# A change to a kernel

A Trainium2 kernel in raw Bass. Each change is traced through the code before it is run; then its result is given, and at the end why.

## The inputs

From the reference program:

~~~python
kernel_name = 'mk_conv_attn_hybrid_d2_conv_nchw512_r4_4478a4'
~~~

The reference program's inputs, by name, type and shape:

~~~text
x: float32 [2, 128, 16, 16]
L0_conv_log_A: float32 [16]
L0_conv_dt_w: float32 [16]
L0_conv_dt_b: float32 []
L0_conv_ln_w: float32 [16, 16]
L0_conv_ln_b: float32 [16, 16]
L1_attn_w_qkv: float32 [384, 128]
L1_attn_w_out: float32 [128, 128]
L1_attn_b_out: float32 [128]
~~~

## The kernel

This version passes the check below. Parts that the changes do not touch are left out, as marked.

~~~python
import math
from contextlib import ExitStack
import concourse.bass as bass
from concourse import mybir
F32 = mybir.dt.float32
F16 = mybir.dt.float16
BF16 = mybir.dt.bfloat16
U32 = mybir.dt.uint32
ALU = mybir.AluOpType
ACT = mybir.ActivationFunctionType
AX_X = mybir.AxisListType.X
P = 128
B, C, HW = 2, 128, 256
D = 16
HALVES = HW // P
NT = B * HALVES
ROWS = P // D
GROUP = C // 32
HEADS, HD = 8, 16
PAIRS = HEADS // 2
HG = 4
NG = B * HEADS // HG
VW = 32
EPS = 1e-5
DECAY = -math.log(0.9)
LO, SA, OUT_LO, SHL, SHR = 16, 24, 32, 39, 40
WIN = 4
HOT_N = SHR + 1 - LO
LN_EXP_SET = 6
WARM_Z, WARM_SCAN = 3, 9
SHIFTS_BEFORE_SUMS, SUMS_BEFORE_SHIFTS = (2, 3, 4, 4), (0, 0, 1, 2)
SHIFT_UNIT = 256.0
def conv_attn_ffn(nc, x, log_A, dt_w, dt_b, ln_w, ln_b, w_qkv, w_out, b_out, out):
    with ExitStack() as ctx:
        def sb(name, shape, dt=F32):
            return ctx.enter_context(nc.sbuf_tensor(name, shape, dt))
        def sem(name):
            return ctx.enter_context(nc.semaphore(name))
        x_sb = sb("x_sb", [P, B, HW])
        wqkv_sb = sb("wqkv_sb", [P, 3, P])
# ... lines 41 to 47 left out
        woutT = sb("woutT", [P, 2, P])
        pcol = sb("pcol", [P, 5])
        dtw_blocks = sb("dtw_blocks", [P, ROWS])
        exp_loga = sb("exp_loga", [P, D])
        ident = sb("ident", [P, P])
        ident16 = sb("ident16", [P, P], F16)
        group_avg = sb("group_avg", [P, P])
        row_mask = sb("row_mask", [P, ROWS])
        qmk = sb("qmk", [P, HW], F16)
        ones_v = sb("ones_v", [P, VW])
        win_w = sb("win_w", [P, D])
        iota_i = sb("iota_i", [P, D])
        cst = sb("cst", [P, B, 6])
        cmv = sb("cmv", [P, B, 3])
        gmv = sb("gmv", [P, B, 3])
        negvar = sb("negvar", [P, B])
        rs_in = sb("rs_in", [P, 2, B])
        rs_ln = sb("rs_ln", [P, 2, B])
        rs = sb("rs", [P, 2, B])
# ... lines 67 to 83 left out
        tln = sb("tln", [P, NT])
        trs = sb("trs", [P, NT])
        xt = sb("xt", [P, NT, C])
        xtT = sb("xtT", [P, NT * P])
        q_parts = sb("q_parts", [P, NT, HEADS, 2, 2, HD], F16)
        k_parts = sb("k_parts", [P, NT, HEADS, 2, 2, HD], F16)
        qT = sb("qT", [P, HEADS, NT * P], F16)
        kT = sb("kT", [P, HEADS, NT * P], F16)
        v_aug = sb("v_aug", [P, NT, HEADS, VW])
        negmax = sb("negmax", [P, NG, HG, HALVES])
        mparts = sb("mparts", [P, NG, HALVES, HG, VW], F16)
        probs = sb("probs", [P, B * HEADS, HALVES, HW])
        ln_sum = sb("ln_sum", [P, NG, HW])
        rsum = sb("rsum", [P, NG, HW])
        oT = sb("oT", [P, NG, HW])
        t2 = sb("t2", [P, NT, C])
        fst = sb("fst", [P, NT, 6])
        fmv = sb("fmv", [P, NT, 2])
        fln = sb("fln", [P, NT])
        frs = sb("frs", [P, NT])
        xf = sb("xf", [P, NT, C])
        t3 = sb("t3", [P, NT, C])
        cold = sb("cold", [P, NT, HOT_N])
# ... lines 107 to 123 left out
        ps = ctx.enter_context(nc.psum_tensor("ps", [P, 8, 512], F32))
# ... lines 125 to 127 left out
        pcol_ps = ps[:, 5, 0:5]
        z_ps = ps[:, 7, 32:32 + NT * ROWS]
        xtT_ps = ps[:, 0:2, 0:HW]
        qkv_ps = ps[:, 2:6, :]
        qT_ps = [ps[:, 0, :].bitcast(F16), ps[:, 6, :].bitcast(F16)]
        kT_ps = [ps[:, 1, :].bitcast(F16), ps[:, 6, :].bitcast(F16)]
        s1_ps = [ps[:, 0, :], ps[:, 1, :]]
        s2_ps = [ps[:, 2:4, :], ps[:, 4:6, :]]
        woutT_ps = ps[:, 7, 0:2 * P]
        mT_ps = ps[:, 7, 0:HW // 2].bitcast(F16)
        pv_ps, sum_ps = ps[:, 6, 0:HW], ps[:, 7, HW:2 * HW]
        proj_ps, y_ps = ps[:, 0:2, 0:HW], ps[:, 4:6, 0:HW]
        s_x = [sem(f"x{b}_in") for b in range(B)]
        s_wqkv, s_wout, s_params, s_bc = sem("wqkv_in"), sem("wout_in"), sem("params_in"), sem("bc_in")
        s_ident, s_gavg, s_consts, s_pad = sem("ident"), sem("gavg"), sem("consts"), sem("pads")
        s_pool = sem("pool_step")
        s_dve = sem("dve_step")
        s_act = sem("act_step")
        s_gst, s_gps, s_rsin, s_rs = sem("gstats"), sem("gavg_done"), sem("rs_in"), sem("rs_ready")
        s_y0c, s_xh, s_y0 = sem("y0_coefs"), sem("xh_ready"), sem("y0_ready")
        s_xhT, s_y0T, s_pcolT, s_wTp = sem("xhT_done"), sem("y0T_done"), sem("pcolT_done"), sem("wT_done")
# ... lines 149 to 152 left out
        s_abs = sem("abs_ready")
        s_spl, s_spa, s_dec, s_aT = sem("softplus_ln"), sem("softplus_a"), sem("decay_ready"), sem("aT_done")
        s_t1, s_tmv, s_trs, s_xt = sem("t1_ready"), sem("tvar_ready"), sem("trs_ready"), sem("xt_ready")
        s_xtTp, s_xtT, s_qkv = sem("xtT_done"), sem("xtT_ready"), sem("qkv_done")
        s_hi, s_v, s_lo = sem("hi_ready"), sem("v_ready"), sem("lo_ready")
        s_qTp, s_kTp, s_even, s_odd = sem("qT_done"), sem("kT_done"), sem("even_stacks"), sem("odd_stacks")
        s_s1, s_max, s_mp, s_mT = sem("s1_done"), sem("max_ready"), sem("mparts_ready"), sem("mT_done")
        s_mre, s_mro = sem("even_shifts"), sem("odd_shifts")
        s_s2, s_exp, s_pv, s_oT = sem("s2_done"), sem("exp_done"), sem("pv_done"), sem("oT_ready")
        s_sum, s_lns, s_rsum = sem("sums_done"), sem("ln_sum_ready"), sem("rsum_ready")
        s_wpad, s_wo, s_woT = sem("wout_padded"), sem("woutT_done"), sem("woutT_ready")
        s_proj, s_t2 = sem("proj_done"), sem("t2_ready")
        s_t1b, s_fmv, s_frs, s_t3 = sem("t1b_ready"), sem("fvar_ready"), sem("frs_ready"), sem("t3_ready")
        s_yT, s_y0s, s_y1, s_out = sem("yT_done"), sem("y0s_ready"), sem("y1s_ready"), sem("out_done")
        block = ctx.enter_context(nc.Block())
        def twice(v):
            return v.rearrange("p (h d) -> p h d", d=HD).unsqueeze(2).broadcast_to([P, HEADS, 2, HD])
        def tiles(b):
            return range(HALVES * b, HALVES * (b + 1))
        @block.sync
        def _(sp):
            xv = x.rearrange("b c h w -> c b (h w)")
            for b in range(B):
                sp.dma_start(x_sb[:, b, :], xv[:, b, :]).then_inc(s_x[b], 16)
            sp.dma_start(wqkv_sb[:], w_qkv.rearrange("(k p) h -> p k h", p=P)).then_inc(s_wqkv, 16)
            sp.dma_start(wout_sb[:], w_out).then_inc(s_wout, 16)
            yv = out.rearrange("b c h w -> c b (h w)")
            for b in range(B):
                sp.wait_ge((s_y0s, s_y1)[b], 1)
                sp.dma_start(yv[:, b, :], y_sb[:, b, :]).then_inc(s_out, 16)
            sp.wait_ge(s_out, 16 * B)
        @block.gpsimd
        def _(pool):
            given = {}
            def link(ins, s=s_pool):
                given[s] = given.get(s, 0) + 1
                ins.then_inc(s, 1)
                pool.wait_ge(s, given[s])
            link(pool.memset(ident[:], 0.0))
            link(pool.memset(group_avg[:], 1.0 / GROUP))
# ... lines 193 to 202 left out
            link(pool.affine_select(out=row_mask[:], in_=row_mask[:], compare_op=ALU.is_ge, fill=0.0, base=D - 1,
                               pattern=[[D, ROWS]], channel_multiplier=-1), s_gavg)
            pool.wait_ge(s_ident, 1)
            link(pool.tensor_copy(ident16[:], ident[:]), s_consts)
            qv, kv = (m[:].rearrange("p (g a e) t -> p g a e t", a=2, e=2) for m in (qT, kT))
            for e in range(2):
                free = slice(P // 2 * (1 - e), P // 2 * (2 - e))
                link(pool.memset(kT[:].rearrange("p (a e) t -> p a e t", e=2)[free, :, e, :], 0.0))
                for a in range(2):
                    row = P // 2 * (1 - e) + VW * a
                    link(pool.memset(kv[row:row + 2, :, a, e, :], SHIFT_UNIT), s_pad)
                link(pool.memset(qT[:].rearrange("p (a e) t -> p a e t", e=2)[free, :, e, :], 0.0), s_pad)
            link(pool.memset(v_aug[:], 0.0), s_pad)
            link(pool.memset(mparts[:], 0.0), s_pad)
            link(pool.iota(qmk[:], pattern=[[1, HW]], base=0, channel_multiplier=-1,
                           allow_small_or_imprecise_dtypes=True))
            link(pool.tensor_scalar(qmk[:], qmk[:], 0.0, 0.0, ALU.max, ALU.add), s_consts)
            link(pool.memset(wout_pad[:], 0.0))
            pool.wait_ge(s_wout, 16)
            pool.tensor_copy(wout_pad[:].rearrange("p g j w -> p (g j) w")[:, :, 0:HD],
                             wout_sb[:].rearrange("p (h d) -> p h d", d=HD)).then_inc(s_wpad, 1)
            link(pool.memset(ones_v[:], 1.0), s_consts)
            link(pool.iota(iota_i[:], pattern=[[1, D]], base=0, channel_multiplier=0,
                      allow_small_or_imprecise_dtypes=True), s_consts)
            link(pool.iota(win_w[:], pattern=[[1, D]], base=1 << 23, channel_multiplier=0,
                      allow_small_or_imprecise_dtypes=True), s_consts)
            pool.wait_ge(s_bc, 48)
            for b in range(B):
                pool.wait_ge(s_t1, b + 1)
                for t in tiles(b):
                    pool.tensor_tensor(t1b[:, t, :], t1[:, t, :], bout_bc[:], ALU.add).then_inc(s_t1b, 1)
        @block.scalar
        def _(act):
# ... lines 236 to 241 left out
            act.dma_start(params[4:5, :].rearrange("p (r d) -> p r d", d=D),
                          dt_w.rearrange("(a r d) -> a r d", a=1, r=1).broadcast_to([1, ROWS, D])).then_inc(s_params, 16)
            act.dma_start(loga_bc[:], log_A.rearrange("(a d) -> a d", a=1).broadcast_to([P, D])).then_inc(s_bc, 16)
            act.dma_start(dtb_bc[:], dt_b.broadcast_to([P, 1])).then_inc(s_bc, 16)
            act.dma_start(bout_bc[:], b_out.rearrange("(a d) -> a d", a=1).broadcast_to([P, P])).then_inc(s_bc, 16)
            steps = [0]
            def link(ins):
                steps[0] += 1
                ins.then_inc(s_act, 1)
                act.wait_ge(s_act, steps[0])
            act.wait_ge(s_rsin, 1)
            link(act.activation(rs_ln[:], rs_in[:], ACT.Ln))
            act.activation(rs[:], rs_ln[:], ACT.Exp, scale=-0.5).then_inc(s_rs, 1)
            act.wait_ge(s_y0c, 2)
            def y0_part(b):
                act.activation(y0[:, b, :], x_sb[:, b, :], ACT.Identity, bias=neg_ms[:, b:b + 1],
                               scale=one_s[:, b:b + 1]).then_inc(s_y0, 1)
            y0_part(0)
            act.wait_ge(s_pcol, 1)
            act.wait_ge(s_xhT, 2)
            for h in range(HALVES):
                act.activation(xn[:, HALVES + h, :], xhT_ps[:, 1, P * h:P * (h + 1)], ACT.Identity,
                               bias=pcol[:, 2 + h:3 + h], scale=pcol[:, h:h + 1]).then_inc(s_xna, 1)
            y0_part(1)
            act.wait_ge(s_bc, 48)
            act.activation(exp_loga[:], loga_bc[:], ACT.Exp).then_inc(s_ela, 1)
            act.wait_ge(s_z, 1)
            act.activation(sp_abs[:], z_ps, ACT.Abs, bias=dtb_bc[:]).then_inc(s_abs, 1)
            act.wait_ge(s_abs, 1)
            link(act.activation(sp_exp[:], sp_abs[:], ACT.Exp, scale=-1.0))
            act.activation(sp_ln[:], sp_exp[:], ACT.Ln, bias=1.0).then_inc(s_spl, 1)
            for b in range(B):
                act.wait_ge(s_spa, b + 1)
                act.activation(decay[:, b, :, :], sp_a[:, D * b:D * (b + 1)].unsqueeze(2).broadcast_to([P, D, D]),
                               ACT.Exp, scale=-1.0).then_inc(s_dec, 1)
            act.wait_ge(s_wTp, 1)
            act.mul(wT[:, 0, :], w_ps[:, 0:P], 1.0 / (math.sqrt(HD) * DECAY)).then_inc(s_wT, 1)
            act.copy(wT[:, 1:3, :], w_ps[:, P:3 * P].rearrange("p (k h) -> p k h", k=2)).then_inc(s_wT, 1)
            for b in range(B):
# ... lines 281 to 284 left out
            def high_parts(t):
                act.wait_ge(s_qkv, t + 1)
                act.copy(q_parts[:, t, :, 0, :, :], twice(qkv_ps[:, t, 0:P])).then_inc(s_hi, 1)
                act.copy(k_parts[:, t, :, :, 0, :], twice(qkv_ps[:, t, P:2 * P])).then_inc(s_hi, 1)
            def v_part(t):
                act.wait_ge(s_lo, 2 * t + 2)
                if t == 0:
                    act.wait_ge(s_pad, 7)
                act.copy(v_aug[:, t, :, 0:HD],
                         qkv_ps[:, t, 2 * P:3 * P].rearrange("p (h d) -> p h d", d=HD)).then_inc(s_v, 1)
            def even_stacks(b):
                for src, dst, s_done in ((qT_ps, qT, s_qTp), (kT_ps, kT, s_kTp)):
                    act.wait_ge(s_done, b + 1)
                    act.copy(dst[:].rearrange("p (a e) t -> p a e t", e=2)[0:P // 2, :, 0, HW * b:HW * (b + 1)],
                             src[b][0:P // 2, :].rearrange("p (a t) -> p a t", a=PAIRS)).then_inc(s_even, 1)
            def even_shifts(g):
                act.wait_ge(s_mT, g + 1)
                act.copy(qT[:].rearrange("p (a e) t -> p a e t", e=2)[P // 2:P, 2 * (g % 2):2 * (g % 2) + 2, 0,
                                                                      HW * (g // 2):HW * (g // 2 + 1)],
                         mT_ps[P // 2:P, :].unsqueeze(1).broadcast_to([P // 2, 2, HW])).then_inc(s_mre, 1)
            high_parts(0)
            high_parts(1)
# ... lines 307 to 312 left out
            act.copy(woutT[:].rearrange("p g c -> p (g c)"), woutT_ps).then_inc(s_woT, 1)
            v_part(2)
            v_part(3)
            even_stacks(1)
            def token_scale(b):
                act.wait_ge(s_fmv, 2 * b + 2)
                link(act.activation(fln[:, 2 * b:2 * b + 2], fmv[:, 2 * b:2 * b + 2, 1], ACT.Ln, bias=EPS))
                act.activation(frs[:, 2 * b:2 * b + 2], fln[:, 2 * b:2 * b + 2], ACT.Exp, scale=-0.5)\
                   .then_inc(s_frs, 1)
            def invert(g):
                act.wait_ge(s_sum, g + 1)
                act.activation(ln_sum[:, g, :], sum_ps, ACT.Ln).then_inc(s_lns, 1)
                act.wait_ge(s_lns, g + 1)
                act.activation(rsum[:, g, :], ln_sum[:, g, :], ACT.Exp, scale=-1.0).then_inc(s_rsum, 1)
            for c in range(B * HEADS // 2):
                if c % 2 == 0:
                    even_shifts(c // 2)
                act.wait_ge(s_s2, c + 1)
                act.activation(probs[:, 2 * c:2 * c + 2, :, :].rearrange("p h k q -> p (h k q)"),
                               s2_ps[c % 2].rearrange("p a n -> p (a n)"), ACT.Exp, scale=DECAY)\
                   .then_inc(s_exp, 1)
                if c in (3, 5):
                    invert(c // 2 - 1)
            invert(2)
            token_scale(0)
            invert(3)
            token_scale(1)
            act.wait_ge(s_yT, B)
            act.copy(y_sb[:, 1, :], y_ps[:, 1, :]).then_inc(s_y1, 1)
        @block.vector
        def _(dve):
            steps = [0]
            def link(*many):
                for ins in many:
                    steps[0] += 1
                    ins.then_inc(s_dve, 1)
                dve.wait_ge(s_dve, steps[0])
# ... lines 350 to 354 left out
            for b in range(B):
                dve.scalar_tensor_tensor(cmv[:, b, 2:3], cmv[:, b, 0:1], cmv[:, b, 0:1], cmv[:, b, 1:2],
                                         ALU.mult, ALU.add).then_inc(s_gst, 1)
            dve.wait_ge(s_gps, 1)
            link(dve.tensor_copy(gmv[:], g_ps))
# ... lines 360 to 367 left out
            dve.wait_ge(s_gavg, 2)
            dve.tensor_scalar(dtw_blocks[:], row_mask[:], pcol[:, 4:5], None, ALU.mult).then_inc(s_dtw, 1)
            dve.wait_ge(s_rs, 1)
            for b in range(B):
                dve.tensor_scalar(xh[:, b, :], x_sb[:, b, :], cmv[:, b, 0:1], rs[:, 1, b:b + 1],
                                  ALU.subtract, ALU.mult).then_inc(s_xh, 1)
                if b == 0:
                    dve.tensor_scalar(one_s[:], rs[:, 0, :], 1.0, None, ALU.add).then_inc(s_y0c, 1)
                    dve.scalar_tensor_tensor(neg_ms[:], gmv[:, :, 0], -1.0, rs[:, 0, :], ALU.mult, ALU.mult)\
                       .then_inc(s_y0c, 1)
            dve.wait_ge(s_xhT, 1)
            for h in range(HALVES):
                dve.tensor_scalar(xn[:, h, :], xhT_ps[:, 0, P * h:P * (h + 1)], pcol[:, h:h + 1], pcol[:, 2 + h:3 + h],
                                  ALU.mult, ALU.add).then_inc(s_xnv, 1)
            dve.wait_ge(s_abs, 1)
            dve.wait_ge(s_bc, 48)
# ... lines 384 to 390 left out
            for b in range(B):
# ... lines 392 to 396 left out
                for t in tiles(b):
                    dve.tensor_tensor_scan(hs[:, t, :], aT_ps[:, b, P * (t % 2):P * (t % 2 + 1)], xn[:, t, :], 0.0,
                                           ALU.mult, ALU.add).then_inc(s_scan, 1)
            for b in range(B):
                dve.wait_ge(s_y0T, b + 1)
# ... lines 402 to 411 left out
            for t in range(NT):
                dve.wait_ge(s_trs, t // 2 + 1)
                dve.wait_ge(s_tmv, t + 1)
                dve.tensor_scalar(xt[:, t, :], t1[:, t, :], tmv[:, t, 0:1], trs[:, t:t + 1],
                                  ALU.subtract, ALU.mult).then_inc(s_xt, 1)
            for b in range(B):
                dve.wait_ge(s_xtTp, b + 1)
                dve.tensor_copy(xtT[:, HW * b:HW * (b + 1)], xtT_ps[:, b, :]).then_inc(s_xtT, 1)
            def low_parts(t):
                dve.wait_ge(s_hi, 2 * t + 2)
                dve.tensor_tensor(q_parts[:, t, :, 1, :, :], twice(qkv_ps[:, t, 0:P]), q_parts[:, t, :, 0, :, :],
                                  ALU.subtract).then_inc(s_lo, 1)
                dve.tensor_tensor(k_parts[:, t, :, :, 1, :], twice(qkv_ps[:, t, P:2 * P]), k_parts[:, t, :, :, 0, :],
                                  ALU.subtract).then_inc(s_lo, 1)
            def odd_stacks(b):
                for src, dst, s_done in ((qT_ps, qT, s_qTp), (kT_ps, kT, s_kTp)):
                    if b == 1 and dst is kT:
                        largest(5)
                    dve.wait_ge(s_done, b + 1)
                    dve.tensor_copy(dst[:].rearrange("p (a e) t -> p a e t", e=2)[P // 2:P, :, 1, HW * b:HW * (b + 1)],
                                    src[b][P // 2:P, :].rearrange("p (a t) -> p a t", a=PAIRS)).then_inc(s_odd, 1)
            def odd_shifts(g):
                dve.wait_ge(s_mT, g + 1)
                dve.tensor_copy(qT[:].rearrange("p (a e) t -> p a e t", e=2)[0:P // 2, 2 * (g % 2):2 * (g % 2) + 2, 1,
                                                                             HW * (g // 2):HW * (g // 2 + 1)],
                                mT_ps[0:P // 2, :].unsqueeze(1).broadcast_to([P // 2, 2, HW])).then_inc(s_mro, 1)
            def normalise(g):
                dve.wait_ge(s_rsum, g + 1)
                dve.wait_ge(s_pv, g + 1)
                dve.tensor_tensor(oT[:, g, :], pv_ps, rsum[:, g, :], ALU.mult).then_inc(s_oT, 1)
            def residual(b):
                dve.wait_ge(s_proj, b + 1)
                dve.wait_ge(s_t1b, 2 * b + 2)
                dve.tensor_tensor(t2[:, 2 * b:2 * b + 2, :], proj_ps[:, b, :].rearrange("p (t c) -> p t c", c=C),
                                  t1b[:, 2 * b:2 * b + 2, :], ALU.add).then_inc(s_t2, 1)
                dve.wait_ge(s_t2, b + 1)
                link(*[dve.bn_stats(fst[:, t, :], t2[:, t, :]) for t in tiles(b)])
                for t in tiles(b):
                    dve.bn_aggr(fmv[:, t, :], fst[:, t, :]).then_inc(s_fmv, 1)
            def token_norm(b):
                dve.wait_ge(s_frs, b + 1)
                dve.wait_ge(s_fmv, 2 * b + 2)
                link(*[dve.tensor_scalar(xf[:, t, :], t2[:, t, :], fmv[:, t, 0:1], frs[:, t:t + 1],
                                         ALU.subtract, ALU.mult) for t in tiles(b)])
            def table():
                link(dve.tensor_scalar(cold[:], xf[:, :, LO:LO + HOT_N], 0.5, 16.0, ALU.is_le, ALU.mult),
                     dve.tensor_scalar(mark[:], xf[:, :, 0], 0.5, None, ALU.is_gt),
                     dve.tensor_scalar(is_shl[:], xf[:, :, SHL], 0.5, None, ALU.is_gt),
                     dve.tensor_scalar(either[:], xf[:, :, SHR], 0.5, None, ALU.is_gt))
                for k in range(3):
                    dve.tensor_tensor(cand[:, :, k, :], cold[:, :, WIN * k:WIN * k + D],
                                      win_w[:].unsqueeze(1).broadcast_to([P, NT, D]), ALU.add).then_inc(s_dve, 1)
                steps[0] += 3
                link(dve.tensor_tensor(either[:], is_shl[:], either[:], ALU.max))
                link(dve.tensor_reduce(first[:], cand[:], AX_X, ALU.min),
                     dve.tensor_tensor(either[:], either[:], mark[:], ALU.mult),
                     dve.tensor_scalar(sgn[:], is_shl[:], 2.0, -1.0, ALU.mult, ALU.add))
                link(dve.tensor_scalar(idx[:], first[:].bitcast(U32), 15, None, ALU.bitwise_and))
                link(dve.tensor_tensor(amt0[:], idx[:, :, 2], sgn[:], ALU.mult),
                     dve.scalar_tensor_tensor(val[:], idx[:, :, 1], 16.0, idx[:, :, 0], ALU.mult, ALU.add))
                link(dve.tensor_scalar(amt[:], amt0[:], 16.0, None, ALU.add),
                     dve.tensor_scalar(off[:], either[:], -32.0, 32.0, ALU.mult, ALU.add))
                link(dve.tensor_tensor(shifted[:], val[:], amt[:], ALU.logical_shift_left),
                     dve.tensor_tensor(t3[:], t2[:], xf[:], ALU.add))
                link(*[dve.tensor_scalar(nib[:, :, k], shifted[:], 16 + 4 * k, 15, ALU.logical_shift_right,
                                         ALU.bitwise_and) for k in range(2)])
                link(dve.tensor_tensor(nib_on[:], nib[:], off[:].unsqueeze(2).broadcast_to([P, NT, 2]), ALU.add))
                link(dve.tensor_tensor(eq[:], iota_i[:].unsqueeze(1).unsqueeze(1).broadcast_to([P, NT, 2, D]),
                                       nib_on[:].unsqueeze(3).broadcast_to([P, NT, 2, D]), ALU.is_equal))
                for k in range(2):
                    window = t3[:, :, OUT_LO + WIN * k:OUT_LO + WIN * k + D]
                    ins = dve.scalar_tensor_tensor(window, eq[:, :, k, :], 2.0, window, ALU.mult, ALU.add)
                    if k == 0:
                        link(ins)
                    else:
                        ins.then_inc(s_t3, 1)
            def largest(h):
                g = h // HG
                dve.wait_ge(s_s1, h + 1)
                dve.tensor_reduce(negmax[:, g, h % HG, :], s1_ps[h % 2].rearrange("p (q k) -> p q k", q=HALVES),
                                  AX_X, ALU.max, negate=True).then_inc(s_max, 1)
                if h % HG == HG - 1:
                    dve.wait_ge(s_max, h + 1)
                    if g == 0:
                        dve.wait_ge(s_pad, 8)
                    nm = negmax[:, g, :, :].rearrange("p (a e) t -> p t e a", e=2)
                    parts = [mparts[:, g, :, :, i].rearrange("p t (e a) -> p t e a", e=2) for i in range(2)]
                    link(*[dve.tensor_scalar(parts[0][:, :, 1 - e, :], nm[:, :, e, :], 1 / SHIFT_UNIT, None, ALU.mult)
                           for e in range(2)])
                    for e in range(2):
                        dve.scalar_tensor_tensor(parts[1][:, :, 1 - e, :], nm[:, :, e, :], 1 / SHIFT_UNIT,
                                                 parts[0][:, :, 1 - e, :], ALU.mult, ALU.subtract).then_inc(s_mp, 1)
            low_parts(0)
            low_parts(1)
            odd_stacks(0)
            largest(0)
            largest(1)
            low_parts(2)
            largest(2)
            low_parts(3)
            largest(3)
            largest(4)
            odd_shifts(0)
            odd_stacks(1)
            largest(6)
            largest(7)
            for h in range(8, B * HEADS):
                largest(h)
                if h % HG == 0:
                    odd_shifts(h // HG - 1)
                if h == 12:
                    normalise(0)
            odd_shifts(NG - 1)
            normalise(1)
            residual(0)
            normalise(2)
            token_norm(0)
            normalise(3)
            residual(1)
            token_norm(1)
            dve.wait_ge(s_consts, 5)
            table()
            dve.wait_ge(s_yT, 1)
            dve.tensor_copy(y_sb[:, 0, :], y_ps[:, 0, :]).then_inc(s_y0s, 1)
        @block.tensor
        def _(pe):
            pe.wait_ge(s_gavg, 2)
            pe.wait_ge(s_gst, B)
            pe.matmul(g_ps, group_avg[:], cmv[:], start=True, stop=True).then_inc(s_gps, 1)
            pe.wait_ge(s_ident, 1)
# ... lines 542 to 544 left out
            for k in range(3):
                last = pe.transpose(w_ps[:, P * k:P * (k + 1)], wqkv_sb[:, k, :], ident[:])
            last.then_inc(s_wTp, 1)
            def keep_warm(n):
                for _ in range(n):
                    pe.matmul(ps[:, 0, :], warm[:, 0:P], warm[:], start=True, stop=True)
            for b in range(B):
                pe.wait_ge(s_xh, b + 1)
                for h in range(HALVES):
                    last = pe.transpose(xhT_ps[:, b, P * h:P * (h + 1)], xh[:, b, P * h:P * (h + 1)],
                                        ident[:])
                last.then_inc(s_xhT, 1)
            for b in range(B):
                pe.wait_ge(s_y0, b + 1)
                for h in range(HALVES):
                    last = pe.transpose(y0T_ps[:, b, P * h:P * (h + 1)], y0[:, b, P * h:P * (h + 1)],
                                        ident[:])
                last.then_inc(s_y0T, 1)
            pe.wait_ge(s_dtw, 1)
            for t in range(NT):
# ... lines 565 to 568 left out
                last = pe.matmul(z_ps[:, ROWS * t:ROWS * (t + 1)], xn[:, t, :], dtw_blocks[:], start=True, stop=True)
            last.then_inc(s_z, 1)
            pe.wait_ge(s_warm, 1)
            keep_warm(WARM_Z)
            for t in range(NT):
# ... lines 574 to 577 left out
                if t % 2 == 1:
                    last.then_inc(s_aT, 1)
            keep_warm(WARM_SCAN)
            for b in range(B):
                for t in tiles(b):
                    pe.wait_ge(s_xt, t + 1)
                    last = pe.transpose(xtT_ps[:, b, P * (t % 2):P * (t % 2 + 1)], xt[:, t, :], ident[:])
                last.then_inc(s_xtTp, 1)
            pe.wait_ge(s_wT, 2)
            pe.wait_ge(s_t1, B)
# ... lines 588 to 592 left out
            for g in range(2):
                last = pe.transpose(woutT_ps[:, P * g:P * (g + 1)], wout_pad[:, g, :, :].rearrange("p j w -> p (j w)"),
                                    ident[:])
            last.then_inc(s_wo, 1)
            pe.wait_ge(s_consts, 1)
            def q_and_k(b):
                for o, s_done, dst in ((0, s_qTp, qT_ps[b]), (1, s_kTp, kT_ps[b])):
                    if b == 1 and o == 1:
                        scores_by_query(6)
                        pe.wait_ge(s_even, 2 * b + 1)
                        pe.wait_ge(s_odd, 2 * b + 1)
                    for t in tiles(b):
                        pe.wait_ge(s_lo, 2 * t + 1 + o)
                        for a in range(PAIRS):
                            src = (k_parts if o else q_parts)[:, t, 2 * a:2 * a + 2, :, :, :]
                            last = pe.transpose(dst[:, HW * a + P * (t % 2):HW * a + P * (t % 2 + 1)],
                                                src.rearrange("p h i j d -> p (h i j d)"), ident16[:])
                    last.then_inc(s_done, 1)
            def scores_by_query(h):
                b, e = h // HEADS, h % HEADS
                if e == 0:
                    pe.wait_ge(s_even, 2 * b + 2)
                    pe.wait_ge(s_odd, 2 * b + 2)
                if h == 0:
                    pe.wait_ge(s_pad, 6)
                if h >= 2:
                    pe.wait_ge(s_max, h - 1)
                for t in range(HALVES):
                    last = pe.matmul(s1_ps[h % 2][:, HW * t:HW * (t + 1)],
                                     qT[:, e, HW * b + P * t:HW * b + P * (t + 1)],
                                     kT[:, e, HW * b:HW * (b + 1)], start=True, stop=True)
                last.then_inc(s_s1, 1)
            def shift_rows(g):
                pe.wait_ge(s_mp, 2 * g + 2)
                if g == 0:
                    pe.wait_ge(s_woT, 1)
                else:
                    pe.wait_ge(s_mre, g)
                    pe.wait_ge(s_mro, g)
                    if SUMS_BEFORE_SHIFTS[g]:
                        pe.wait_ge(s_lns, SUMS_BEFORE_SHIFTS[g])
                for t in range(HALVES):
                    last = pe.transpose(mT_ps[:, P * t:P * (t + 1)],
                                        mparts[:, g, t, :, :].rearrange("p h w -> p (h w)"), ident16[:])
                last.then_inc(s_mT, 1)
            def scores_by_key(c):
                g = c // 2
                pe.wait_ge(s_mre, g + 1)
                pe.wait_ge(s_mro, g + 1)
                if c >= 2:
                    pe.wait_ge(s_exp, c - 1)
                if c < B:
                    pe.wait_ge(s_lo, 2 * HALVES * (c + 1))
                    pe.wait_ge(s_v, HALVES * (c + 1))
                    pe.wait_ge(s_consts, 2)
                for i in range(2):
                    h = 2 * c + i
                    b, e = h // HEADS, h % HEADS
                    for t in range(HALVES):
                        dst = s2_ps[c % 2][:, i, HW * t:HW * (t + 1)]
                        pe.matmul(dst, kT[:, e, HW * b + P * t:HW * b + P * (t + 1)], qT[:, e, HW * b:HW * (b + 1)],
                                  start=True, stop=False)
                        last = pe.matmul(dst[:, P * t:HW], ident16[:], qmk[:, 0:HW - P * t], start=False, stop=True)
                last.then_inc(s_s2, 1)
            def values(g):
                b = g // 2
                if g > 0:
                    pe.wait_ge(s_oT, g)
                for t in range(HALVES):
                    for j in range(HG):
                        last = pe.matmul(pv_ps[VW * j:VW * (j + 1), :],
                                         v_aug[:, 2 * b + t, HG * (g % 2) + j, :], probs[:, HG * g + j, t, :],
                                         start=(t == 0), stop=(t == HALVES - 1))
                last.then_inc(s_pv, 1)
            def sums(g):
                if g == 0:
                    pe.wait_ge(s_consts, 3)
                    pe.wait_ge(s_odd, 2 * B)
                pe.wait_ge(s_exp, 2 * g + 2)
                if g > 0:
                    pe.wait_ge(s_lns, g)
                shifts = SHIFTS_BEFORE_SUMS[g]
                pe.wait_ge(s_mre, shifts)
                pe.wait_ge(s_mro, shifts)
                for t in range(HALVES):
                    for j in range(HG):
                        last = pe.matmul(sum_ps[VW * j:VW * (j + 1), :], ones_v[:], probs[:, HG * g + j, t, :],
                                         start=(t == 0), stop=(t == HALVES - 1))
                last.then_inc(s_sum, 1)
            def project(b):
                pe.wait_ge(s_oT, 2 * b + 2)
                pe.wait_ge(s_max, B * HEADS)
                for t in range(HALVES):
                    for g in range(2):
                        last = pe.matmul(proj_ps[:, b, P * t:P * (t + 1)], oT[:, 2 * b + g, P * t:P * (t + 1)],
                                         woutT[:, g, :], start=(g == 0), stop=(g == 1))
                last.then_inc(s_proj, 1)
            def output():
                pe.wait_ge(s_t3, 1)
                pe.wait_ge(s_exp, B * HEADS // 2)
                for b in range(B):
                    for t in range(HALVES):
                        last = pe.transpose(y_ps[:, b, P * t:P * (t + 1)], t3[:, 2 * b + t, :], ident[:])
                    last.then_inc(s_yT, 1)
            q_and_k(0)
            for h in range(5):
                scores_by_query(h)
            shift_rows(0)
            scores_by_query(5)
            q_and_k(1)
            scores_by_key(0)
            scores_by_query(7)
            scores_by_key(1)
            for h in range(8, B * HEADS):
                scores_by_query(h)
                if h % HG == 0:
                    shift_rows(h // HG - 1)
                if h % 2 == 1:
                    scores_by_key((h - 5) // 2)
                if h == 10:
                    sums(0)
                if h == 11:
                    values(0)
                if h == 14:
                    sums(1)
            values(1)
            shift_rows(3)
            scores_by_key(6)
            sums(2)
            scores_by_key(7)
            project(0)
            values(2)
            sums(3)
            values(3)
            project(1)
            output()
_INS = ["x", "L0_conv_log_A", "L0_conv_dt_w", "L0_conv_dt_b", "L0_conv_ln_w", "L0_conv_ln_b",
        "L1_attn_w_qkv", "L1_attn_w_out", "L1_attn_b_out"]
_OUTS = [((2, 128, 16, 16), "float32")]
def kernel(**inputs):
    import numpy as _np
    import concourse.bacc as _bacc
# ... lines 735 to 738 left out
    for name in _INS:
# ... lines 740 to 743 left out
        args.append(nc.dram_tensor(f"in_{name}_dram", a.shape, _mybir.dt.from_np(a.dtype), kind="ExternalInput").ap())
    for i, (shape, dtype) in enumerate(_OUTS):
        dt = _mybir.dt.from_np(_np.dtype(dtype))
        args.append(nc.dram_tensor(f"out_{i}_dram", shape, dt, kind="ExternalOutput").ap())
# ... lines 748 to 751 left out
~~~

## The check

Each version is built for the chip and then run in the instruction-level simulator with its race detector on. The run must end, and the outputs must be finite and agree with the reference within bounds. A version can fail by a data race, a semaphore race, a deadlock, NaN or inf, wrong values, a read of memory that it has not written, or a refusal by the build. The simulator fills memory that was never written with NaN and refuses most reads of bytes that still belong to an earlier tile. The race detector takes semaphore waits and drains, with what follows from them, as order. Queue order serves between TensorE's matmuls and transposes, except in the row-tile case below; on another engine it does not order a compute instruction's write after an earlier compute instruction's read, whatever the distance. It also counts as data races, when nothing orders them, two engines on one PSUM bank and 32-partition quadrant, reads included; two matmuls from different row tiles of one tiling mode into one bank and quadrant; and two Pool instructions in which different Q7 cores both read or both write the same 16 partitions, the cores being counted from each operand's start partition. A wait on an engine's compute instruction covers its earlier compute instructions. Most reads of SBUF or PSUM bytes last written under another tensor's name are refused, padding included.

## Change 1, to the kernel above

~~~diff
--- before.py
+++ after.py
@@ -28,7 +28,6 @@
 HOT_N = SHR + 1 - LO
 LN_EXP_SET = 6
 WARM_Z, WARM_SCAN = 3, 9
-SHIFTS_BEFORE_SUMS, SUMS_BEFORE_SHIFTS = (2, 3, 4, 4), (0, 0, 1, 2)
 SHIFT_UNIT = 256.0
 def conv_attn_ffn(nc, x, log_A, dt_w, dt_b, ln_w, ln_b, w_qkv, w_out, b_out, out):
     with ExitStack() as ctx:
@@ -54,7 +53,6 @@
         group_avg = sb("group_avg", [P, P])
         row_mask = sb("row_mask", [P, ROWS])
         qmk = sb("qmk", [P, HW], F16)
-        ones_v = sb("ones_v", [P, VW])
         win_w = sb("win_w", [P, D])
         iota_i = sb("iota_i", [P, D])
         cst = sb("cst", [P, B, 6])
@@ -90,11 +88,12 @@
         qT = sb("qT", [P, HEADS, NT * P], F16)
         kT = sb("kT", [P, HEADS, NT * P], F16)
         v_aug = sb("v_aug", [P, NT, HEADS, VW])
-        negmax = sb("negmax", [P, NG, HG, HALVES])
+        negmax = sb("negmax", [P, NG, HALVES, HG])
         mparts = sb("mparts", [P, NG, HALVES, HG, VW], F16)
         probs = sb("probs", [P, B * HEADS, HALVES, HW])
-        ln_sum = sb("ln_sum", [P, NG, HW])
-        rsum = sb("rsum", [P, NG, HW])
+        pvq = sb("pvq", [P, NG, HW // VW, VW])
+        rsum = sb("rsum", [P, NG, HW // VW])
+        on = sb("on", [P, NG, HW // VW, VW])
         oT = sb("oT", [P, NG, HW])
         t2 = sb("t2", [P, NT, C])
         fst = sb("fst", [P, NT, 6])
@@ -135,7 +134,7 @@
         s2_ps = [ps[:, 2:4, :], ps[:, 4:6, :]]
         woutT_ps = ps[:, 7, 0:2 * P]
         mT_ps = ps[:, 7, 0:HW // 2].bitcast(F16)
-        pv_ps, sum_ps = ps[:, 6, 0:HW], ps[:, 7, HW:2 * HW]
+        pv_ps = ps[:, 6, 0:HW]
         proj_ps, y_ps = ps[:, 0:2, 0:HW], ps[:, 4:6, 0:HW]
         s_x = [sem(f"x{b}_in") for b in range(B)]
         s_wqkv, s_wout, s_params, s_bc = sem("wqkv_in"), sem("wout_in"), sem("params_in"), sem("bc_in")
@@ -159,7 +158,7 @@
         s_s1, s_max, s_mp, s_mT = sem("s1_done"), sem("max_ready"), sem("mparts_ready"), sem("mT_done")
         s_mre, s_mro = sem("even_shifts"), sem("odd_shifts")
         s_s2, s_exp, s_pv, s_oT = sem("s2_done"), sem("exp_done"), sem("pv_done"), sem("oT_ready")
-        s_sum, s_lns, s_rsum = sem("sums_done"), sem("ln_sum_ready"), sem("rsum_ready")
+        s_pvq, s_rsum, s_on = sem("pvq_ready"), sem("rsum_ready"), sem("on_ready")
         s_wpad, s_wo, s_woT = sem("wout_padded"), sem("woutT_done"), sem("woutT_ready")
         s_proj, s_t2 = sem("proj_done"), sem("t2_ready")
         s_t1b, s_fmv, s_frs, s_t3 = sem("t1b_ready"), sem("fvar_ready"), sem("frs_ready"), sem("t3_ready")
@@ -212,7 +211,8 @@
                     row = P // 2 * (1 - e) + VW * a
                     link(pool.memset(kv[row:row + 2, :, a, e, :], SHIFT_UNIT), s_pad)
                 link(pool.memset(qT[:].rearrange("p (a e) t -> p a e t", e=2)[free, :, e, :], 0.0), s_pad)
-            link(pool.memset(v_aug[:], 0.0), s_pad)
+            link(pool.memset(v_aug[:], 0.0))
+            link(pool.memset(v_aug[:, :, :, HD:HD + 1], 1.0), s_pad)
             link(pool.memset(mparts[:], 0.0), s_pad)
             link(pool.iota(qmk[:], pattern=[[1, HW]], base=0, channel_multiplier=-1,
                            allow_small_or_imprecise_dtypes=True))
@@ -221,7 +221,6 @@
             pool.wait_ge(s_wout, 16)
             pool.tensor_copy(wout_pad[:].rearrange("p g j w -> p (g j) w")[:, :, 0:HD],
                              wout_sb[:].rearrange("p (h d) -> p h d", d=HD)).then_inc(s_wpad, 1)
-            link(pool.memset(ones_v[:], 1.0), s_consts)
             link(pool.iota(iota_i[:], pattern=[[1, D]], base=0, channel_multiplier=0,
                       allow_small_or_imprecise_dtypes=True), s_consts)
             link(pool.iota(win_w[:], pattern=[[1, D]], base=1 << 23, channel_multiplier=0,
@@ -319,11 +318,6 @@
                 link(act.activation(fln[:, 2 * b:2 * b + 2], fmv[:, 2 * b:2 * b + 2, 1], ACT.Ln, bias=EPS))
                 act.activation(frs[:, 2 * b:2 * b + 2], fln[:, 2 * b:2 * b + 2], ACT.Exp, scale=-0.5)\
                    .then_inc(s_frs, 1)
-            def invert(g):
-                act.wait_ge(s_sum, g + 1)
-                act.activation(ln_sum[:, g, :], sum_ps, ACT.Ln).then_inc(s_lns, 1)
-                act.wait_ge(s_lns, g + 1)
-                act.activation(rsum[:, g, :], ln_sum[:, g, :], ACT.Exp, scale=-1.0).then_inc(s_rsum, 1)
             for c in range(B * HEADS // 2):
                 if c % 2 == 0:
                     even_shifts(c // 2)
@@ -331,11 +325,7 @@
                 act.activation(probs[:, 2 * c:2 * c + 2, :, :].rearrange("p h k q -> p (h k q)"),
                                s2_ps[c % 2].rearrange("p a n -> p (a n)"), ACT.Exp, scale=DECAY)\
                    .then_inc(s_exp, 1)
-                if c in (3, 5):
-                    invert(c // 2 - 1)
-            invert(2)
             token_scale(0)
-            invert(3)
             token_scale(1)
             act.wait_ge(s_yT, B)
             act.copy(y_sb[:, 1, :], y_ps[:, 1, :]).then_inc(s_y1, 1)
@@ -435,10 +425,20 @@
                 dve.tensor_copy(qT[:].rearrange("p (a e) t -> p a e t", e=2)[0:P // 2, 2 * (g % 2):2 * (g % 2) + 2, 1,
                                                                              HW * (g // 2):HW * (g // 2 + 1)],
                                 mT_ps[0:P // 2, :].unsqueeze(1).broadcast_to([P // 2, 2, HW])).then_inc(s_mro, 1)
+            def by_query(g):
+                dve.wait_ge(s_pv, g + 1)
+                dve.transpose(pvq[:, g, :, :].rearrange("p a w -> p (a w)"), pv_ps).then_inc(s_pvq, 1)
+            def invert(g):
+                dve.wait_ge(s_pvq, g + 1)
+                dve.reciprocal(rsum[:, g, :], pvq[:, g, :, HD]).then_inc(s_rsum, 1)
             def normalise(g):
                 dve.wait_ge(s_rsum, g + 1)
-                dve.wait_ge(s_pv, g + 1)
-                dve.tensor_tensor(oT[:, g, :], pv_ps, rsum[:, g, :], ALU.mult).then_inc(s_oT, 1)
+                dve.tensor_tensor(on[:, g, :, :], pvq[:, g, :, :],
+                                  rsum[:, g, :].unsqueeze(2).broadcast_to([P, HW // VW, VW]), ALU.mult)\
+                   .then_inc(s_on, 1)
+            def by_dim(g):
+                dve.wait_ge(s_on, g + 1)
+                dve.transpose(oT[:, g, :], on[:, g, :, :].rearrange("p a w -> p (a w)")).then_inc(s_oT, 1)
             def residual(b):
                 dve.wait_ge(s_proj, b + 1)
                 dve.wait_ge(s_t1b, 2 * b + 2)
@@ -487,20 +487,18 @@
                         ins.then_inc(s_t3, 1)
             def largest(h):
                 g = h // HG
+                quadrant = 2 * (1 - h % 2) + h % HG // 2
                 dve.wait_ge(s_s1, h + 1)
-                dve.tensor_reduce(negmax[:, g, h % HG, :], s1_ps[h % 2].rearrange("p (q k) -> p q k", q=HALVES),
+                dve.tensor_reduce(negmax[:, g, :, quadrant], s1_ps[h % 2].rearrange("p (q k) -> p q k", q=HALVES),
                                   AX_X, ALU.max, negate=True).then_inc(s_max, 1)
                 if h % HG == HG - 1:
                     dve.wait_ge(s_max, h + 1)
                     if g == 0:
                         dve.wait_ge(s_pad, 8)
-                    nm = negmax[:, g, :, :].rearrange("p (a e) t -> p t e a", e=2)
-                    parts = [mparts[:, g, :, :, i].rearrange("p t (e a) -> p t e a", e=2) for i in range(2)]
-                    link(*[dve.tensor_scalar(parts[0][:, :, 1 - e, :], nm[:, :, e, :], 1 / SHIFT_UNIT, None, ALU.mult)
-                           for e in range(2)])
-                    for e in range(2):
-                        dve.scalar_tensor_tensor(parts[1][:, :, 1 - e, :], nm[:, :, e, :], 1 / SHIFT_UNIT,
-                                                 parts[0][:, :, 1 - e, :], ALU.mult, ALU.subtract).then_inc(s_mp, 1)
+                    parts = [mparts[:, g, :, :, i] for i in range(2)]
+                    link(dve.tensor_scalar(parts[0], negmax[:, g, :, :], 1 / SHIFT_UNIT, None, ALU.mult))
+                    dve.scalar_tensor_tensor(parts[1], negmax[:, g, :, :], 1 / SHIFT_UNIT, parts[0],
+                                             ALU.mult, ALU.subtract).then_inc(s_mp, 1)
             low_parts(0)
             low_parts(1)
             odd_stacks(0)
@@ -515,18 +513,35 @@
             odd_stacks(1)
             largest(6)
             largest(7)
-            for h in range(8, B * HEADS):
-                largest(h)
-                if h % HG == 0:
-                    odd_shifts(h // HG - 1)
-                if h == 12:
-                    normalise(0)
-            odd_shifts(NG - 1)
+            largest(8)
+            odd_shifts(1)
+            largest(9)
+            by_query(0)
+            largest(10)
+            invert(0)
+            largest(11)
+            normalise(0)
+            largest(12)
+            by_dim(0)
+            odd_shifts(2)
+            largest(13)
+            by_query(1)
+            largest(14)
+            invert(1)
+            largest(15)
             normalise(1)
+            odd_shifts(3)
+            by_dim(1)
+            by_query(2)
+            invert(2)
             residual(0)
             normalise(2)
+            by_dim(2)
             token_norm(0)
+            by_query(3)
+            invert(3)
             normalise(3)
+            by_dim(3)
             residual(1)
             token_norm(1)
             dve.wait_ge(s_consts, 5)
@@ -623,14 +638,12 @@
                                      kT[:, e, HW * b:HW * (b + 1)], start=True, stop=True)
                 last.then_inc(s_s1, 1)
             def shift_rows(g):
-                pe.wait_ge(s_mp, 2 * g + 2)
+                pe.wait_ge(s_mp, g + 1)
                 if g == 0:
                     pe.wait_ge(s_woT, 1)
                 else:
                     pe.wait_ge(s_mre, g)
                     pe.wait_ge(s_mro, g)
-                    if SUMS_BEFORE_SHIFTS[g]:
-                        pe.wait_ge(s_lns, SUMS_BEFORE_SHIFTS[g])
                 for t in range(HALVES):
                     last = pe.transpose(mT_ps[:, P * t:P * (t + 1)],
                                         mparts[:, g, t, :, :].rearrange("p h w -> p (h w)"), ident16[:])
@@ -657,28 +670,17 @@
             def values(g):
                 b = g // 2
                 if g > 0:
-                    pe.wait_ge(s_oT, g)
+                    pe.wait_ge(s_pvq, g)
+                else:
+                    pe.wait_ge(s_odd, 2 * B)
+                    pe.wait_ge(s_even, 2 * B)
+                pe.wait_ge(s_exp, 2 * g + 2)
                 for t in range(HALVES):
                     for j in range(HG):
                         last = pe.matmul(pv_ps[VW * j:VW * (j + 1), :],
                                          v_aug[:, 2 * b + t, HG * (g % 2) + j, :], probs[:, HG * g + j, t, :],
                                          start=(t == 0), stop=(t == HALVES - 1))
                 last.then_inc(s_pv, 1)
-            def sums(g):
-                if g == 0:
-                    pe.wait_ge(s_consts, 3)
-                    pe.wait_ge(s_odd, 2 * B)
-                pe.wait_ge(s_exp, 2 * g + 2)
-                if g > 0:
-                    pe.wait_ge(s_lns, g)
-                shifts = SHIFTS_BEFORE_SUMS[g]
-                pe.wait_ge(s_mre, shifts)
-                pe.wait_ge(s_mro, shifts)
-                for t in range(HALVES):
-                    for j in range(HG):
-                        last = pe.matmul(sum_ps[VW * j:VW * (j + 1), :], ones_v[:], probs[:, HG * g + j, t, :],
-                                         start=(t == 0), stop=(t == HALVES - 1))
-                last.then_inc(s_sum, 1)
             def project(b):
                 pe.wait_ge(s_oT, 2 * b + 2)
                 pe.wait_ge(s_max, B * HEADS)
@@ -703,26 +705,20 @@
             scores_by_key(0)
             scores_by_query(7)
             scores_by_key(1)
-            for h in range(8, B * HEADS):
-                scores_by_query(h)
-                if h % HG == 0:
-                    shift_rows(h // HG - 1)
-                if h % 2 == 1:
-                    scores_by_key((h - 5) // 2)
-                if h == 10:
-                    sums(0)
-                if h == 11:
-                    values(0)
-                if h == 14:
-                    sums(1)
-            values(1)
+            for g in range(2, NG):
+                scores_by_query(HG * g)
+                shift_rows(g - 1)
+                scores_by_query(HG * g + 1)
+                values(g - 2)
+                scores_by_key(2 * g - 2)
+                scores_by_query(HG * g + 2)
+                scores_by_key(2 * g - 1)
+                scores_by_query(HG * g + 3)
             shift_rows(3)
+            values(2)
             scores_by_key(6)
-            sums(2)
             scores_by_key(7)
             project(0)
-            values(2)
-            sums(3)
             values(3)
             project(1)
             output()
~~~

### Trace

1. The diff, hunk by hunk.
- Constants: the two shift/sum ordering tuples go.
- SBUF: `ones_v`, `ln_sum` and the old `rsum` go; `pvq`, `on` and a small `rsum` [P, 4, 8] come. `negmax` becomes [P, NG, HALVES, HG].
- PSUM: `sum_ps` (bank 7, columns 256-511) goes; `pv_ps` stays in bank 6.
- Semaphores: `s_sum`, `s_lns` go; `s_pvq`, `s_on` come; `s_rsum` stays.
- Pool: the `v_aug` zero memset moves to `s_pool`, a ones memset at column HD takes `s_pad`; the `ones_v` memset with its `s_consts` increment goes.
- ACT: `invert` and its calls go.
- DVE: `by_query`, `invert`, a new `normalise`, `by_dim`; `largest` writes a quadrant column and gives one `s_mp` per group; a new call order.
- PE: `shift_rows` waits `g + 1`; `values` gets new waits; `sums` goes; a new call order.

2. SBUF space. Per partition, 8 KiB of `ln_sum` and old `rsum` plus 128 bytes of `ones_v` leave; 4 + 4 KiB and 128 bytes enter. There is no growth.

3. `s_pad`. For each e: two `kv` memsets and one `qT` memset, so 6 after the loop. The ones memset makes 7 and `mparts` makes 8. `v_part` waits 7, `largest` waits 8, `scores_by_query` waits 6: all agree. The ones memset follows the zero memset through `link` on `s_pool`, so it cannot be overtaken. ACT writes only columns `0:HD`, so column 16 keeps its 1.0.

4. Does the sum come out in the right place? `values` writes rows 32j to 32j+31 of `pv_ps`; row 32j+16 is the sum of `probs` over keys. The Trainium skill (VectorE page) says that the DVE transpose works in separate 32×32 blocks. So `pvq[32j+q, g, a, w]` is `pv_ps[32j+w, 32a+q]`, and `pvq[:, g, :, HD]` is the sum per query and head. `rsum` broadcasts over w, and `by_dim` transposes back with head j in rows 32j onwards. Row 16 becomes 1, but `wout_pad` is zero beyond HD, so `woutT` drops it. Every row of `pv_ps` is written, since each `v_aug` operand has 32 columns. Shapes are [P, 256] on both sides, fp32, PSUM read by DVE and SBUF written: legal.

5. `negmax` layout. Previously head a, e of a group went to quadrant index (1-e, a). Now `quadrant = 2 * (1 - h % 2) + h % HG // 2`: h%4 = 0, 1, 2, 3 gives 2, 0, 3, 1, the same place. The four columns are filled before `dve.wait_ge(s_max, h + 1)`. `parts[0]` is linked before `parts[1]` reads it. `s_mp` totals g+1, matching `pe.wait_ge(s_mp, g + 1)`.

6. Bank 6. Could `values(0)` overwrite `kT_ps[1]` while it is being read? It waits `s_odd` 4 and `s_even` 4; both stacks of both batches are two increments per call, so 4 is complete. For g > 0 `s_pvq` g says `by_query(g-1)` has read the bank. `by_query(g)` waits `s_pv` g+1. The removed DVE read of `pv_ps` in `normalise` leaves no other reader. Closed.

7. Bank 7. With `sum_ps` gone only `mT_ps` remains after `woutT_ps`. `shift_rows(g)` waits `s_mre` g and `s_mro` g, and `s_woT` for g = 0. The two readers use partitions 0-63 and 64-127, hence different quadrants. Closed.

8. `probs` and `v_aug`. `values(g)` waits `s_exp` 2g+2, thus exps 2g and 2g+1. `scores_by_key(0)` and `(1)` waited `s_v` 2 and 4 earlier on PE, covering all four tiles before `values(2)`. Closed.

9. New DVE chain. `invert(g)` waits `s_pvq` g+1, `normalise` waits `s_rsum` g+1, which covers the earlier transpose, and `by_dim` waits `s_on` g+1. Each g has its own slice. `project(b)` waits `s_oT` 2b+2. Closed.

10. Circular waits in the new order, first trip g = 2: PE query 8, `shift_rows(1)` (needs `s_mp` 2, from `largest(7)`), query 9, `values(0)` (`s_exp` 2), keys 2, queries 10, key 3, 11. DVE: `largest(8)`, `odd_shifts(1)`, `largest(9)`, `by_query(0)`; each producer precedes. Trip g = 3: `values(1)` needs `s_pvq` 1, given before `largest(10)`, and `s_exp` 4, keys 2 and 3 issued. DVE's `by_query(1)` after `largest(13)` finds `values(1)` issued after query 13. Last: `shift_rows(3)` needs `s_mp` 4 and `s_mro` 3; `values(2)` needs `s_exp` 6, key 5 issued. Key 6 needs `odd_shifts(3)`, which waits only `s_mT` 4. `project(0)` needs `s_oT` 2. `residual(0)` then `token_norm(0)` needs `s_frs` 1, from ACT after exp 7, and key 7 is ahead of `project(0)`. `values(3)` needs `s_pvq` 3 and `s_exp` 8. `by_query(3)` then follows. No cycle.

11. `s_consts`. Who gives it, and who waits? In the passing code: `ident16` 1, `qmk` tensor_scalar 2, `ones_v` 3, `iota_i` 4, `win_w` 5. The waits on the other engines were 1 for `ident16`, 2 for `qmk`, 3 for `ones_v` in `sums`, and `dve.wait_ge(s_consts, 5)` before `table()`. These match the printed increments. Now the `ones_v` increment is gone: `ident16` 1, `qmk` 2, `iota_i` 3, `win_w` 4. PE's waits 1 and 2 still hold.

12. Is the DVE wait lowered too? The hunk shows `dve.wait_ge(s_consts, 5)` as an unchanged context line after `token_norm(1)`. `link` adds one each time, and no later Pool line increments `s_consts`. Could a left-out line supply one? An increment before `ident16` would have let PE's wait of 1 pass without `ident16`, and the old numbering fits the five printed ones exactly; the diff adds none anywhere. So the semaphore stops at 4.

13. Consequence: DVE never issues `table()`, so `s_t3` stays 0. PE's `output()` waits `s_t3` 1, `s_yT` stays 0, ACT waits `s_yT` 2, and SP waits `s_y0s` 1. The run cannot end, on any schedule.

14. Weighing. Layout, bank hand-overs, new chain and call order all close. The one fault is the stale threshold 5 against a total of 4, certain on every schedule and with no race found ahead of it. The forecast is a hang at the DVE wait before `table()`.

Verdict before the run: it deadlocks (chance of passing: 3 in 100).

### Result

The version deadlocked.

~~~text
DeadlockException: Deadlock detected!
simulate(): machine quiescent with 18 timeline(s) still parked — deadlock:
  core 0 I-232: parked on SemWait { wait: SyncWait { sync_type: semaphore, id: 175, ant_name: Some("yT_done"), wait_mode: sem_ge_imm, wait_value: Some(2), wait_reg: None }, receive_overhead_ns: 8 }
  core 0 I-463: parked on SemWait { wait: SyncWait { sync_type: semaphore, id: 108, ant_name: Some("consts"), wait_mode: sem_ge_imm, wait_value: Some(5), wait_reg: None }, receive_overhead_ns: 7 }
  core 0 I-57: parked on SemWait { wait: SyncWait { sync_type: semaphore, id: 176, ant_name: Some("y0s_ready"), wait_mode: sem_ge_imm, wait_value: Some(1), wait_reg: None }, receive_overhead_ns: 0 }
  core 0 I-832: parked on SemWait { wait: SyncWait { sync_type: semaphore, id: 174, ant_name: Some("t3_ready"), wait_mode: sem_ge_imm, wait_value: Some(1), wait_reg: None }, receive_overhead_ns: 12 }
[cut]
~~~

## Trying a fix

Steps 11 to 13 found this fault. I-463, parked on "consts" with wait_value 5, is `dve.wait_ge(s_consts, 5)` against a total of 4; I-832 on "t3_ready", I-232 on "yT_done" and I-57 on "y0s_ready" follow from it. The message is cut. The threshold has to become 4.

~~~diff
--- before.py
+++ after.py
@@ -545,5 +545,5 @@
             residual(1)
             token_norm(1)
-            dve.wait_ge(s_consts, 5)
+            dve.wait_ge(s_consts, 4)
             table()
             dve.wait_ge(s_yT, 1)
~~~

The printed Pool lines raise `s_consts` four times, the last for `win_w`, so a wait of 4 is met and still covers `iota_i` and `win_w` before `table()`. No order elsewhere changes. The remaining risk is a fault that the hang hid in `table()` or `output()`, or in the accuracy of the new transposes and `reciprocal`; the first two are unchanged and the layouts close by the trace, so a pass is likely. Chance of passing: 88 in 100.

The patched version passed the check.

The pass shows that `s_consts` reaches 4 and that `table()` and `output()` then run to values within bounds; the patched version was not run on a chip. The patch cures the fault and gives up nothing of the change. "The threshold has to become 4" is too strong: a fifth increment on a later Pool instruction would also meet the old wait.

## Why change 1 failed

A wait for at least a count can pass only if the increments reach its value. Before the change, the memset of `ones_v` supplied the increment that made the total match the wait before `table()`. The lowered wait still comes after `iota_i` and `win_w`, the Pool constants that `table()` reads.

On a chip. The Trainium skill (Debugging Trainium Hangs) names an unsatisfiable semaphore wait as a cause of hangs. A chip run is not run.

The trace in hindsight. The forecast was right, by the true cause. Steps 11 and 12 decided it, and step 13 gives the chain of parked waits. Recounted, `s_pad` reaches 8, `s_mp` 4, and the SBUF exchange is 8 KiB plus 128 bytes each way. Step 12 leaned partly on left-out lines, reasoning that the old numbering leaves no room for a hidden increment; the two runs bear it out, since a wait of 5 never passed and a wait of 4 did. The pass of the patched version settles, for the simulator, the doubts closed in steps 3 to 10 on pads, layout, banks 6 and 7, and call order. On a chip these are not run.

To carry over. When a change deletes an instruction that increments a counting semaphore, recount the remaining increments and compare them with every wait on that semaphore, on all engines, including waits in lines the diff leaves untouched.
